# Prelude rework of the graph kernel: fewer key-extraction rounds, key copies split between the Vector and Scalar engines, slot-node work moved past the path flag, merged general-path branches, and parameterised gather rows

A Trainium2 kernel in raw Bass, reviewed for correctness before it was run.

## The reference

~~~python
import numpy as np
import jax
import jax.numpy as jnp
def _softmax(x, axis=-1):
    return jax.nn.softmax(x, axis=axis)
def _gelu(x):
    return jax.nn.gelu(x, approximate=True)
def _silu(x):
    return jax.nn.silu(x)
def _sigmoid(x):
    return jax.nn.sigmoid(x)
def _layernorm(x, axis=-1, eps=1e-05):
    m = jnp.mean(x, axis=axis, keepdims=True)
    v = jnp.var(x, axis=axis, keepdims=True)
    return (x - m) / jnp.sqrt(v + eps)
def _scatter_add(tgt, idx, src, axis=0):
    return tgt.at[idx].add(src)
def _segment_sum(src, seg, n):
    return jax.ops.segment_sum(src, seg, n)
kernel_name = 'mk_gnn_preln_d1_gnn_r64_739004'
def setup_inputs(seed: int=0):
    np.random.seed(seed)
    _w = jnp.asarray
    def _rec_inputs():
        import jax
        import jax.numpy as jnp
        _gk = jax.random.key(seed)
        x = -0.000202 + 1 * jax.random.normal(jax.random.fold_in(_gk, 1), (100000, 128), jnp.float32)
        _s = jax.random.randint(jax.random.fold_in(_gk, 2), (25000,), 0, 100000, jnp.int32)
        _d = jax.random.randint(jax.random.fold_in(_gk, 3), (25000,), 0, 100000, jnp.int32)
        _loop = jnp.arange(100000, dtype=jnp.int32)
        src = jnp.concatenate([_s, _d, _loop])
        dst = jnp.concatenate([_d, _s, _loop])
        _o = jnp.argsort(dst, stable=True)
        src = src[_o]
        dst = dst[_o]
        return (x, src, dst)
    x, src, dst = _rec_inputs()
    def _L0_gnn_setup():
        import jax, jax.numpy as jnp
        import numpy as np
        N_NODES = 50000
        N_EDGES = 12500
        D_IN, D_HID, D_OUT = (128, 256, 128)
        key = jax.random.key(seed)
        ks = jax.random.split(key, 12)
        s = lambda k, fi, fo: jax.random.normal(k, (fi, fo), jnp.float32) * (1.0 / np.sqrt(fi))
        return {'features': jax.random.normal(ks[0], (N_NODES, D_IN), jnp.float32), 'ws0': s(ks[1], D_IN, D_HID), 'wn0': s(ks[2], D_IN, D_HID), 'b0': jnp.zeros((D_HID,), jnp.float32), 'ws1': s(ks[3], D_HID, D_HID), 'wn1': s(ks[4], D_HID, D_HID), 'b1': jnp.zeros((D_HID,), jnp.float32), 'ws2': s(ks[5], D_HID, D_OUT), 'wn2': s(ks[6], D_HID, D_OUT), 'b2': jnp.zeros((D_OUT,), jnp.float32), 'src': jax.random.randint(ks[7], (N_EDGES,), 0, N_NODES, jnp.int32), 'dst': jax.random.randint(ks[8], (N_EDGES,), 0, N_NODES, jnp.int32)}
    _L0_gnn_all = _L0_gnn_setup()
    _L0_gnn_in = {k: v for k, v in _L0_gnn_all.items() if k in ('ws0', 'wn0', 'b0', 'ws1', 'wn1', 'b1', 'ws2', 'wn2', 'b2')}
    del _L0_gnn_all
    return {'x': x, 'src': src, 'dst': dst, 'L0_gnn_ws0': _L0_gnn_in['ws0'], 'L0_gnn_wn0': _L0_gnn_in['wn0'], 'L0_gnn_b0': _L0_gnn_in['b0'], 'L0_gnn_ws1': _L0_gnn_in['ws1'], 'L0_gnn_wn1': _L0_gnn_in['wn1'], 'L0_gnn_b1': _L0_gnn_in['b1'], 'L0_gnn_ws2': _L0_gnn_in['ws2'], 'L0_gnn_wn2': _L0_gnn_in['wn2'], 'L0_gnn_b2': _L0_gnn_in['b2']}
def reference(x, src, dst, L0_gnn_ws0, L0_gnn_wn0, L0_gnn_b0, L0_gnn_ws1, L0_gnn_wn1, L0_gnn_b1, L0_gnn_ws2, L0_gnn_wn2, L0_gnn_b2):
    import jax
    import jax.numpy as jnp
    def _L0_gnn_ref(features, ws0, wn0, b0, ws1, wn1, b1, ws2, wn2, b2, src, dst):
        import jax, jax.numpy as jnp
        import numpy as np
        N_NODES = 50000
        N_EDGES = 12500
        D_IN, D_HID, D_OUT = (128, 256, 128)
        n = features.shape[0]
        deg = jax.ops.segment_sum(jnp.ones_like(src, jnp.float32), dst, num_segments=n)
        inv_deg = jnp.where(deg > 0, 1.0 / jnp.maximum(deg, 1.0), 0.0)[:, None]
        def sage(h, w_self, w_neigh, b):
            agg = jax.ops.segment_sum(h[src], dst, num_segments=n) * inv_deg
            return h @ w_self + agg @ w_neigh + b
        h = jax.nn.relu(sage(features, ws0, wn0, b0))
        h = jax.nn.relu(sage(h, ws1, wn1, b1))
        h = sage(h, ws2, wn2, b2)
        return h
    h = jnp.maximum(_layernorm(x, axis=-1), 0.0)
    x = x + _L0_gnn_ref(h, L0_gnn_ws0, L0_gnn_wn0, L0_gnn_b0, L0_gnn_ws1, L0_gnn_wn1, L0_gnn_b1, L0_gnn_ws2, L0_gnn_wn2, L0_gnn_b2, src, dst)
    return x
_drawn_inputs = setup_inputs
def setup_inputs(seed=0):
    import zlib
    import numpy as np
    out = dict(_drawn_inputs(seed))
    spreads = {'L0_gnn_b0': (0.0, 0.1), 'L0_gnn_b1': (0.0, 0.1), 'L0_gnn_b2': (0.0, 0.1)}
    factors = {}
    for name, (base, spread) in spreads.items():
        noise = np.random.default_rng([zlib.crc32(name.encode()), seed]).standard_normal(out[name].shape)
        drawn = base * np.exp(spread * noise) if base else spread * noise
        out[name] = jnp.asarray(drawn.astype(out[name].dtype))
    for name, factor in factors.items():
        out[name] = (out[name] * factor).astype(out[name].dtype)
    return out
~~~

## The kernel before

This version passed the check below.

Parts that the change does not touch are left out, as marked.

~~~python
import concourse.bass as bass
from concourse import mybir
from contextlib import ExitStack
FP32 = mybir.dt.float32
FP32R = mybir.dt.float32r
I32 = mybir.dt.int32
ALU = mybir.AluOpType
ACT = mybir.ActivationFunctionType
AX = mybir.AxisListType
P = 128
N_NODES = 100000
N_EDGES = 150000
D = 128
H = 256
PAIR = 2 * P
SLOTS = 4
PAIRS = -(-N_NODES // (PAIR * SLOTS)) * SLOTS
NODE_TILES = 2 * PAIRS
SHARED = 2
CHUNKS = 7
ACT_CHUNKS = 4
TRIPLES = -(-NODE_TILES // (3 * SLOTS)) * SLOTS
TP = -(-3 * TRIPLES // CHUNKS)
TILES = CHUNKS * TP
N_ROWS = NODE_TILES * P
N_PAD = 3 * TRIPLES * P
GROUP = 4 * P
GROUPS = N_ROWS // GROUP
ROW = 60
ROWS = N_EDGES // ROW
WIN = 300
SHARED_FROM = SHARED * TRIPLES
SHARED_CHUNK = SHARED_FROM // TP
SHARED_CHUNKS = CHUNKS - SHARED_CHUNK
EP = 125
EW = N_EDGES // EP
SENTINEL = 1 << 20
EPS = 1e-5
ROUNDS = 14
L1_SPLIT = 1
LAYER_MEM = 12600
GE_MEM = 2400
class Step:
    def __init__(self, use, slot, total, looped, slots):
        self.use, self.slot, self.total, self.looped, self.slots = use, slot, total, looped, slots
        self.n = use * slots + slot if not looped or slot else use * slots
        self.half = slot % 2
    def back(self, lag):
# ... lines 49 to 67 left out
def build(nc, x, src, dst, dst_starts, windows, ws0, wn0, b0, ws1, wn1, b1, ws2, wn2, b2, out):
    p_dram = nc.dram_tensor("p_rows", [N_ROWS, H], FP32).ap()
    q_dram = nc.dram_tensor("q_rows", [N_ROWS, H], FP32).ap()
    z_dram = nc.dram_tensor("z_rows", [N_ROWS, D], FP32).ap()
    h0_sums = nc.dram_tensor("h0_sums", [N_ROWS, D], FP32).ap()
    p_sums = nc.dram_tensor("p_sums", [N_ROWS, H], FP32).ap()
    z_sums = nc.dram_tensor("z_sums", [N_ROWS, D], FP32).ap()
    y_dram = nc.dram_tensor("y_rows", [N_PAD, D], FP32).ap()
    degree_dram = nc.dram_tensor("general_degrees", [N_ROWS, 1], FP32).ap()
    src_flat = src.rearrange("(p w) -> p w", w=EW)
    dst_flat = dst.rearrange("(p w) -> p w", w=EW)
    with ExitStack() as ctx:
        def sb(name, shape, dt=FP32):
            return ctx.enter_context(nc.sbuf_tensor(name, shape, dt))
        def sem(name):
            return ctx.enter_context(nc.semaphore(name))
# ... lines 84 to 115 left out
        WIDE = CHUNKS * WIN
# ... lines 117 to 190 left out
        ge_taken = [0]
        def ge_part(rows, width):
            at = ge_taken[0]
            ge_taken[0] += width
# ... lines 195 to 218 left out
        ps_agg, ps_turn = (ctx.enter_context(nc.psum_tensor(f"ps_{k}", [P, 512], FP32)) for k in ("agg", "turn"))
        ps_hid = [ctx.enter_context(nc.psum_tensor(f"ps_hid{i}", [P, 512], FP32)) for i in range(2)]
        ps_out = [ctx.enter_context(nc.psum_tensor(f"ps_out{i}", [P, 1024], FP32)) for i in range(2)]
# ... lines 222 to 228 left out
        w_hi_ready, w_ready = sem("w_hi_ready"), sem("w_ready")
        dst_loaded, starts_loaded, counted = sem("dst_loaded"), sem("starts_loaded"), sem("counted")
        rows_found, win_gathered = sem("rows_found"), sem("win_gathered")
        ranked, loops_found, loops_counted = sem("ranked"), sem("loops_found"), sem("loops_counted")
        shared_made, shared_turned = sem("shared_made"), sem("shared_turned")
        prep = sem("prep")
        keys_ready, keys_taken, keys_turned = sem("keys_ready"), sem("keys_taken"), sem("keys_turned")
        faults_ready, faults_summed, flag_set = sem("faults_ready"), sem("faults_summed"), sem("flag_set")
        rows_made, base_turned = sem("rows_made"), sem("base_turned")
        padding_stored = sem("padding_stored")
        nbr_cleared = sem("nbr_cleared")
        class Layer:
            def __init__(self, n):
# ... lines 242 to 295 left out
        ge_tile_loaded, ge_tile_made, ge_tile_stored = sem("ge_tile_loaded"), sem("ge_tile_made"), sem("ge_tile_stored")
        def pair_rows(table, s):
            return table[bass.ds(s.n * PAIR, PAIR), :].rearrange("(j p) f -> p j f", p=P)
        def triple_rows(table, s):
            return table.rearrange("(j r) f -> r j f", j=3)[bass.ds(s.n * P, P), :, :]
        def all_stored(eng, stored, per_slot):
            for one in stored:
                eng.wait_ge(one, per_slot * 16)
        SLOT_USES = PAIRS // SLOTS
        TRIPLE_USES = TRIPLES // SLOTS
        CHUNK_ORDER = [c for one in zip(range(ACT_CHUNKS, CHUNKS), range(ACT_CHUNKS)) for c in one]
        CHUNK_ORDER += [c for c in range(CHUNKS) if c not in CHUNK_ORDER]
        GENERAL = [(x, h0_sums, D), (p_dram, p_sums, H), (z_dram, z_sums, D)]
        ZERO_ROWS = 4 * P
        block = ctx.enter_context(nc.Block())
        @block.sync
        def _(sp):
            sp.dma_start(starts_b, dst_starts.rearrange("(a n) -> a n", a=1).to_broadcast([TP, ROWS])
                         ).then_inc(starts_loaded, 16)
            sp.dma_start(dst_all[:, :], dst_flat).then_inc(dst_loaded, 16)
            sp.dma_start(dst_next[:, :], dst_flat[1:EP, 0:2]).then_inc(dst_loaded, 16)
            sp.dma_start(b0_col[:, :], b0.rearrange("(m p) -> p m", p=P), allow_slow_non_contiguous=True).then_inc(w_loaded, 16)
            sp.dma_start(weights[:, W0, :], ws0).then_inc(w_loaded, 16)
            sp.dma_start(weights[:, W0 + 1, :], wn0).then_inc(w_loaded, 16)
            w1 = weights[:, W1:W1 + 4, :].rearrange("p (m t) n -> p t m n", t=2)
            sp.dma_start(w1[:, 0], wn1.rearrange("(m p) n -> p m n", p=P)).then_inc(w_loaded, 16)
# ... lines 322 to 328 left out
            sp.dma_start(y_dram[N_ROWS:N_PAD, :].rearrange("(j p) f -> p j f", p=P),
                         ones[:, :].rearrange("p (a f) -> p a f", a=1).to_broadcast([P, 3 * TRIPLES - NODE_TILES, D])
                         ).then_inc(padding_stored, 16)
            def general(pass_no):
                table, sums, width = GENERAL[pass_no]
                with sp.If(sp.value_load(general_flag[0:1, 0:1], min_val=0, max_val=1) != 0):
                    if pass_no == 0:
                        sp.dma_start(src_all[:, :], src_flat).then_inc(ge_loaded, 16)
                        sp.wait_ge(ge_zero_made, 1)
                        sp.dma_start(degree_dram.rearrange("(a p c) o -> a p (c o)", a=1, p=P)[0],
                                     zero_rows[:, 0:NODE_TILES]).then_inc(ge_zeroed, 16)
                        sp.wait_ge(ge_zeroed, 16)
                    done = [1, 1 + GROUPS, 1 + 2 * GROUPS][pass_no]
                    before = [0, 0, NODE_TILES][pass_no]
                    with sp.Fori(0, GROUPS) as i:
                        sp.dma_start(sums[bass.ds(i * ZERO_ROWS, ZERO_ROWS), :]
                                     .rearrange("(p j) f -> p (j f)", p=P),
                                     zero_rows[:, 0:4 * width]).then_inc(ge_zeroed, 16)
                        sp.wait_ge(ge_zeroed, i * 16 + (done + 1) * 16)
                        sp.sem_inc(sp_may_load, 1)
                    sp.sem_inc(ge_cleared, 1)
                    if pass_no > 0:
                        rows, added = [None, (q_dram, p_sums), (y_dram, z_sums)][pass_no]
                        sp.wait_ge(ge_put[pass_no], 16 * EW)
                        with sp.Fori(0, NODE_TILES) as i:
                            tile_rows = bass.ds(i * P, P)
                            sp.dma_start(ge_tile[:, 0:width], rows[tile_rows, :]).then_inc(ge_tile_loaded, 16)
                            sp.dma_start(ge_tile[:, H:H + width], added[tile_rows, :]).then_inc(ge_tile_loaded, 16)
                            sp.wait_ge(ge_tile_made, i + (before + 1))
                            sp.sem_inc(sp_may_load, 1)
                            sp.dma_start(rows[tile_rows, :], ge_tile[:, 0:width]).then_inc(ge_tile_stored, 16)
                            sp.wait_ge(ge_tile_stored, i * 16 + (before * 16 + 16))
                            sp.sem_inc(sp_may_load, 1)
                    if pass_no == 0:
                        sp.wait_ge(ge_put[0], 16 * 2 * EW)
                        sp.dma_start(ge_base[:, :], degree_dram.rearrange("(t p) o -> p (t o)", p=P),
                                     allow_slow_non_contiguous=True
                                     ).then_inc(ge_base_loaded, 16)
            def load_own(layer, table, width, s, freed):
                if not s.live():
                    return
                if s.has(SLOTS):
                    sp.wait_ge(freed, s.back(SLOTS).n + 1)
                    sp.sem_inc(sp_may_load, 1)
                sp.dma_start(own[s.slot][:, :, 0:width], pair_rows(table, s)).then_inc(layer.own_loaded[s.slot], 16)
            def layer0_transfers(s):
                if s.live():
                    if s.has(SLOTS):
                        sp.wait_ge(L0.normed, s.back(SLOTS).n + 1)
                        sp.sem_inc(sp_may_load, 1)
                    sp.dma_start(raw[s.slot][:, 0:2, :], pair_rows(x, s)).then_inc(L0.own_loaded[s.slot], 16)
                t = s.back(9)
                if t.live():
# ... lines 382 to 384 left out
                    sp.dma_start(pair_rows(q_dram, t), q_out[t.slot][:, :, :]).then_inc(L0.stored[t.slot], 16)
            sp.wait_ge(flag_set, 1)
            general(0)
            pipeline(sp, layer0_transfers, PAIRS, 9, rounds=3)
# ... lines 389 to 413 left out
        def _(pool):
            pool.iota(iota_row_i[:, :], pattern=[[1, P]], base=0, channel_multiplier=0).then_inc(iota_made, 1)
            pool.iota(iota_col_i[:, :], pattern=[[0, 1]], base=0, channel_multiplier=1).then_inc(iota_made, 1)
            pool.iota(tile_base_i[:, :], pattern=[[P * TP, CHUNKS]], base=0, channel_multiplier=P
                      ).then_inc(iota_made, 1)
            for q in range(SLOTS):
                pool.memset(raw[q][:, 2:4, :], 0.0).then_inc(nbr_cleared, 1)
            for q in range(2):
                pool.memset(h_nbr[q][:, :, D:D + 2], 1.0).then_inc(nbr_cleared, 1)
            pool.memset(inv_degree[:, NODE_TILES:TILES], 1.0).then_inc(nbr_cleared, 1)
            for n, c in enumerate(CHUNK_ORDER):
                pool.wait_ge(rows_found, n + 1)
                pool.indirect_dma_start(win_mem[0:TP, c * 2 * WIN:(c + 1) * 2 * WIN], None, windows,
                                        bass.IndirectOffsetOnAxis(row_index[:, c:c + 1], axis=0),
                                        bounds_check=ROWS - 1, oob_is_err=False).then_inc(win_gathered, 16)
            limit = pool.alloc_register("last_row")
            pool.reg_mov(limit, N_ROWS - 1)
            last_row = pool.snap(limit)
            def general(pass_no):
                table, sums, width = GENERAL[pass_no]
                with pool.If(pool.value_load(general_flag[0:1, 0:1], min_val=0, max_val=1) != 0):
                    if pass_no == 0:
                        pool.memset(zero_rows[:, :], 0.0).then_inc(ge_zero_made, 1)
                        pool.iota(slot_index[:, :], pattern=[[P, TILES]], base=0, channel_multiplier=1
                                  ).then_inc(ge_index_set, 1)
                    pool.wait_ge(ge_cleared, pass_no + 1)
                    with_degree = pass_no == 0
                    puts = 2 if with_degree else 1
                    with pool.Fori(0, EW) as i:
                        pool.wait_ge(ge_index, i + (pass_no * EW + 1))
                        pool.sem_inc(pool_may_go, 1)
                        pool.indirect_dma_start(ge_msg[:, 0:width], None, table,
                                                bass.IndirectOffsetOnAxis(ge_src[:, :], axis=0),
                                                bounds_check=last_row, oob_is_err=False).then_inc(ge_fetched[pass_no], 16)
                        pool.indirect_dma_start(ge_cur[:, 0:width], None, sums,
                                                bass.IndirectOffsetOnAxis(ge_at[:, :], axis=0),
                                                bounds_check=last_row, oob_is_err=False).then_inc(ge_fetched[pass_no], 16)
                        if with_degree:
                            pool.indirect_dma_start(ge_deg[:, :], None, degree_dram,
                                                    bass.IndirectOffsetOnAxis(ge_at[:, :], axis=0),
                                                    bounds_check=N_ROWS - 1, oob_is_err=False
                                                    ).then_inc(ge_fetched[pass_no], 16)
                        pool.wait_ge(ge_new_ready, i + (pass_no * EW + 1))
                        pool.sem_inc(pool_may_go, 1)
                        pool.indirect_dma_start(sums, bass.IndirectOffsetOnAxis(ge_put_at[:, :], axis=0),
                                                ge_new[:, 0:width], None,
                                                bounds_check=last_row, oob_is_err=False).then_inc(ge_put[pass_no], 16)
                        if with_degree:
                            pool.indirect_dma_start(degree_dram, bass.IndirectOffsetOnAxis(ge_put_at[:, :], axis=0),
                                                    ge_deg_new[:, :], None,
                                                    bounds_check=N_ROWS - 1, oob_is_err=False).then_inc(ge_put[pass_no], 16)
                        pool.wait_ge(ge_put[pass_no], i * (16 * puts) + 16 * puts)
                        pool.sem_inc(pool_may_go, 1)
                    if pass_no == 0:
                        pool.wait_ge(ge_index_set, 1)
            def layer0_gathers(table):
                def step(first):
                    if first.live():
                        if first.has(SLOTS):
                            pool.wait_ge(L0.gathered[first.slot], first.use * 32)
                        pool.tensor_copy(gather_at[first.slot][:, 0:2], slot_index[:, bass.ds(first.n * 2, 2)]
                                         ).then_inc(L0.index_copied, 1)
                    s = first.back(1)
                    if s.live():
                        if s.has(SLOTS):
                            pool.wait_ge(L0.normed, s.back(SLOTS).n + 1)
                        pool.wait_ge(L0.index_copied, s.n + 1)
                        pool.sem_inc(pool_may_go, 1)
                        for j in range(2):
                            pool.indirect_dma_start(raw[s.slot][:, 2 + j, :], None, table,
                                                    bass.IndirectOffsetOnAxis(gather_at[s.slot][:, j:j + 1], axis=0),
                                                    bounds_check=last_row, oob_is_err=False
                                                    ).then_inc(L0.gathered[s.slot], 16)
                pipeline(pool, step, PAIRS, 1)
            def gathers(layer, table, rows_in, freed, width):
                def gather(s):
                    if s.has(SLOTS):
                        pool.wait_ge(freed, s.back(SLOTS).n + 1)
                    pool.wait_ge(layer.index_copied, s.n + 1)
                    pool.sem_inc(pool_may_go, 1)
                    for j in range(2):
                        pool.indirect_dma_start(rows_in[s.slot][:, j, 0:width], None, table,
                                                bass.IndirectOffsetOnAxis(gather_at[s.slot][:, j:j + 1], axis=0),
                                                bounds_check=last_row, oob_is_err=False
                                                ).then_inc(layer.gathered[s.slot], 16)
                pipeline(pool, gather, PAIRS, 0)
            def triple_gathers(s):
                if s.has(SLOTS):
                    pool.wait_ge(L2.summed, s.back(SLOTS).n + 1)
                pool.wait_ge(L2.index_copied, s.n + 1)
                pool.sem_inc(pool_may_go, 1)
                for j in range(SHARED):
                    pool.indirect_dma_start(triple_rows_in[s.slot][:, j, :], None, z_dram,
                                            bass.IndirectOffsetOnAxis(gather_at[s.slot][:, j:j + 1], axis=0),
                                            bounds_check=last_row, oob_is_err=False
                                            ).then_inc(L2.gathered[s.slot], 16)
            pool.wait_ge(flag_set, 1)
            pool.wait_ge(nbr_cleared, SLOTS + 3)
            general(0)
            with pool.If(pool.value_load(general_flag[0:1, 0:1], min_val=0, max_val=1) != 0):
                layer0_gathers(h0_sums)
            with pool.Else():
                layer0_gathers(x)
            for q in range(SLOTS):
                pool.memset(nbr[q][:, :, :], 0.0).then_inc(nbr_cleared, 1)
            pool.wait_ge(nbr_cleared, SLOTS + 3 + SLOTS)
            all_stored(pool, L0.stored, 2 * SLOT_USES)
            general(1)
            gathers(L1, p_dram, nbr, L1.summed, H)
            all_stored(pool, L1.stored, 2 * SLOT_USES)
            general(2)
            pipeline(pool, triple_gathers, TRIPLES, 0)
        @block.scalar
        def _(act):
            act.wait_ge(const_made, 1)
            act.wait_ge(starts_loaded, 16)
            for c in range(ACT_CHUNKS):
                if c:
                    act.wait_ge(counted, c)
                act.activation(scratch_act, starts_b, ACT.Sign, scale=-1.0, bias=from_first[:, c:c + 1],
                               accum_out=below[:, c:c + 1]).then_inc(counted, 1)
            act.wait_ge(w_loaded, 16 * 7)
            act.activation(w_hi[:, :, :], weights[:, :, :], ACT.Copy).then_inc(w_hi_ready, 1)
            act.wait_ge(win_gathered, 16 * CHUNKS)
            act.wait_ge(counted, ACT_CHUNKS)
            act.wait_ge(base_turned, 1)
            for c in range(CHUNKS):
                act.activation(wf_apart[:, c, :], win_dst[:, c, :], ACT.Abs, bias=from_middle[:, c:c + 1]
                               ).then_inc(ranked, 1)
            for c in range(CHUNKS):
                act.activation(wf_rank[:, c, :], win_dst[:, c, :], ACT.Identity, bias=tile_base[:, c:c + 1]
                               ).then_inc(ranked, 1)
            act.wait_ge(loops_found, 1)
            act.activation(wf_next, wf_loop, ACT.Copy, accum_out=loop_count[:, :]).then_inc(loops_counted, 1)
            def flagged():
                return act.value_load(general_flag[0:1, 0:1], min_val=0, max_val=1) != 0
            act.wait_ge(flag_set, 1)
            with act.If(flagged()):
                with act.Fori(0, EW) as i:
                    act.wait_ge(ge_var_ready, i + 1)
                    act.activation(ge_std[:, :], ge_moments[:, 1:2], ACT.Sqrt, bias=eps_col[0:EP, :]
                                   ).then_inc(ge_std_ready, 1)
            def nbr_hi_part(layer, s, tiles, width):
                if not s.live():
                    return
                act.wait_ge(layer.gathered[s.slot], (s.use + 1) * 32)
                if s.has(2):
                    act.wait_ge(layer.summed, s.back(2).n + 1)
                act.activation(nbr_hi[s.half][:, 0:tiles, 0:width], nbr[s.slot][:, 0:tiles, 0:width], ACT.Copy
                               ).then_inc(layer.nbr_hi_ready, 1)
            def layer0(general):
                def step(first):
                    t = first.back(2)
# ... lines 567 to 601 left out
                    if t.live():
# ... lines 603 to 605 left out
                        act.activation(cat_hi[t.half][:, :, :], ps_turn[:, :].rearrange("p (k n) -> p k n", k=2),
                                       ACT.Copy).then_inc(L0.hi_ready, 1)
                    t = first.back(5)
                    if t.live():
                        act.wait_ge(L0.h1_made, t.n + 1)
                        if t.has(2):
                            act.wait_ge(L0.dense_done, t.back(2).n + 1)
                        act.activation(hid_hi[t.half][:, :, :], h1[t.half][:, :, :], ACT.Copy
                                       ).then_inc(L0.h1_hi_ready, 1)
                return step
            act.wait_ge(nbr_cleared, SLOTS + 3)
            with act.If(flagged()):
                pipeline(act, layer0(True), PAIRS, 5)
                act.wait_ge(ge_nodes_off, 1)
            with act.Else():
                pipeline(act, layer0(False), PAIRS, 5)
            def layer1(first):
                if first.live():
                    if first.has(2):
# ... lines 625 to 630 left out
                if first.live():
# ... lines 632 to 634 left out
                    act.activation(select[first.half][:, :, :], distance[first.half][:, :, :], ACT.Relu, scale=-1.0,
                                   bias=ones[:, 0:1]).then_inc(L1.selected, 1)
                t = first.back(5)
                if t.live():
# ... lines 639 to 641 left out
                    act.activation(z_out[t.slot][:, :, :],
                                   l1_out[t.half].rearrange("p (j f) -> p j f", j=2)[:, :, 0:D],
                                   ACT.Copy).then_inc(L1.z_ready, 1)
                t = first.back(3)
                if t.live():
# ... lines 647 to 652 left out
            def layer2(s):
                if s.live():
# ... lines 655 to 663 left out
                    act.activation(triple_select[s.half][:, :, :], triple_distance[s.half][:, :, :], ACT.Relu,
                                   scale=-1.0, bias=ones[:, 0:1]).then_inc(L2.selected, 1)
                u = s.back(3)
                if u.live():
# ... lines 668 to 671 left out
        def _(dve):
# ... lines 673 to 684 left out
            done = [0]
            def own_step(ins):
                done[0] += 1
                ins.then_inc(prep, 1)
# ... lines 689 to 733 left out
            for r in range(ROUNDS):
# ... lines 735 to 739 left out
                if r < ROUNDS - 1:
                    for c in range(CHUNKS):
                        dve.wait_ge(keys_ready, r * CHUNKS + c + 1)
                        dve.match_replace(wf_key[:, c, :], best[c], wf_key[:, c, :], 0.0).then_inc(keys_taken, 1)
            dve.wait_ge(keys_ready, ROUNDS * CHUNKS)
            for j in range(SHARED):
                for q in range(SHARED_CHUNKS):
# ... lines 747 to 750 left out
            dve.tensor_scalar(below[:, :], wf_rank[:, :, WIN - 1], P + 1.0, None, op0=ALU.is_lt)
            dve.wait_ge(loops_counted, 1)
            dve.tensor_tensor(faults[0:TP, 2:3], nodes_total[:, :], loop_count[:, :], ALU.not_equal)
            own_step(dve.reduce_max(faults[0:TP, 4:5], keys[:, :, ROUNDS * 8 - 1], AX.X))
            dve.reduce_sum(faults[0:TP, 3:4], below[:, :], AX.X)
            dve.wait_ge(keys_turned, 1)
            dve.tensor_copy(keys_t[:, 0:4 * TP], l1_turn[0][:, 0:4 * TP])
            own_step(dve.tensor_copy(keys_t[:, 4 * TP:TILES], l1_turn[1][:, 0:(CHUNKS - 4) * TP]))
            dve.tensor_scalar(key_i[:, :], keys_t[:, :], -1.0, None, op0=ALU.add)
            own_step(dve.tensor_scalar(empty_t[:, :], keys_t[:, :], 0.0, -float(SENTINEL), op0=ALU.is_equal,
                                       op1=ALU.mult))
            dve.tensor_scalar(slot_index[:, :], key_i[:, :], 7, None, op0=ALU.logical_shift_right)
            own_step(dve.tensor_scalar(node_i[:, :], key_i[:, :], P - 1, None, op0=ALU.bitwise_and))
            own_step(dve.tensor_tensor(slot_node[:, :], node_i[:, :], empty_t[:, :], ALU.add))
            n_own = SHARED_FROM
            dve.wait_ge(shared_turned, 1)
            skipped = SHARED_FROM - SHARED_CHUNK * TP
            for j in range(SHARED):
                last = dve.tensor_copy(shared_t[:, j * TRIPLES:(j + 1) * TRIPLES],
                                       ps_hid[j][:, skipped:skipped + TRIPLES])
            own_step(last)
            own_step(dve.scalar_tensor_tensor(shared_empty[:, :], keys_t[:, 0:n_own], 0.0, shared_t[:, :],
                                              op0=ALU.is_gt, op1=ALU.mult))
            dve.reduce_max(faults[:, 5:6], shared_empty[:, :], AX.X).then_inc(faults_ready, 1)
            dve.wait_ge(faults_summed, 1)
            own_step(dve.reduce_sum(fault_sum[:, :], ps_out[1][:, 0:8], AX.X))
            dve.tensor_scalar(fast[:, :], fault_sum[:, :], 0.0, None, op0=ALU.is_equal)
            own_step(dve.tensor_scalar(general_flag[:, :], fault_sum[0:1, :], 0.0, None, op0=ALU.is_gt))
            dve.sem_inc(flag_set, 1)
            own_step(dve.tensor_tensor(keys_t[:, 0:n_own], keys_t[:, 0:n_own], shared_t[:, :], ALU.add))
            dve.tensor_scalar(merged_i[:, :], keys_t[:, 0:n_own], -1.0, None, op0=ALU.add)
            dve.tensor_scalar(shared_i[:, :], shared_t[:, :], -1.0, None, op0=ALU.add)
            own_step(dve.tensor_scalar(shared_empty[:, :], shared_t[:, :], 0.0, -float(SENTINEL), op0=ALU.is_equal,
                                       op1=ALU.mult))
            dve.tensor_scalar(triple_index[:, :].rearrange("p (s j) -> p j s", j=SHARED),
                              merged_i[:, :].rearrange("p (j s) -> p j s", j=SHARED), 7, None,
                              op0=ALU.logical_shift_right)
            own_step(dve.tensor_scalar(shared_i[:, :], shared_i[:, :], P - 1, None, op0=ALU.bitwise_and))
            blocks = triple_node[:, :].rearrange("p (s b) -> p b s", b=2 * SHARED)
            dve.tensor_copy(blocks[:, 0:SHARED, :], slot_node[:, 0:n_own].rearrange("p (j s) -> p j s", j=SHARED))
            own_step(dve.tensor_tensor(blocks[:, SHARED:2 * SHARED, :],
                                       shared_i[:, :].rearrange("p (j s) -> p j s", j=SHARED),
                                       shared_empty[:, :].rearrange("p (j s) -> p j s", j=SHARED), ALU.add))
            def general(pass_no):
                table, sums, width = GENERAL[pass_no]
                with dve.If(dve.value_load(general_flag[0:1, 0:1], min_val=0, max_val=1) != 0):
# ... lines 797 to 806 left out
                    with dve.Fori(0, EW) as i:
# ... lines 808 to 827 left out
                        fetches = 3 if with_degree else 2
                        dve.wait_ge(ge_fetched[pass_no], i * (16 * fetches) + 16 * fetches)
                        if pass_no == 0:
                            mine(dve.bn_stats(ge_stats[:, :], ge_msg[:, 0:D]))
                            dve.tensor_tensor(ge_deg_new[:, :], ge_deg[:, :], ge_count[:, :], ALU.add)
                            mine(dve.bn_aggr(ge_moments[:, :], ge_stats[:, :]))
                            dve.sem_inc(ge_var_ready, 1)
                            dve.wait_ge(ge_std_ready, i + 1)
                            mine(dve.reciprocal(ge_rstd[:, :], ge_std[:, :]))
                            mine(dve.scalar_tensor_tensor(ge_shift[:, :], ge_moments[:, 0:1], -1.0, ge_rstd[:, :],
# ... lines 838 to 843 left out
                        dve.tensor_tensor(ge_new[:, 0:width], ps_hid[0][0:EP, 0:width], ge_cur[:, 0:width],
                                          ALU.add).then_inc(ge_new_ready, 1)
                        puts = 2 if with_degree else 1
                        dve.wait_ge(ge_put[pass_no], i * (16 * puts) + 16 * puts)
                    if pass_no > 0:
                        with dve.Fori(0, NODE_TILES) as i:
# ... lines 850 to 853 left out
                            if pass_no == 1:
                                made.then_inc(ge_q_made, 1)
                                dve.tensor_scalar(ge_alone[:, :], ge_base[:, bass.ds(i, 1)], 0.0, None,
                                                  op0=ALU.is_equal).then_inc(ge_q_made, 1)
                                dve.wait_ge(ge_q_made, i * 2 + 2)
                                made = dve.scalar_tensor_tensor(ge_tile[:, 0:width], b1_rows[:, :], ge_alone[:, :],
# ... lines 860 to 862 left out
                    if pass_no == 1:
                        dve.memset(slot_node[:, :], -float(SENTINEL)).then_inc(ge_nodes_off, 1)
                        dve.wait_ge(ge_nodes_off, 1)
                    if with_degree:
                        dve.memset(triple_node[:, :], -float(SENTINEL)).then_inc(ge_nodes_set, 1)
                        dve.wait_ge(ge_base_loaded, 16)
                        dve.wait_ge(ge_index_set, 1)
                        dve.tensor_scalar(base_degree[:, 0:NODE_TILES], ge_base[:, :], 1.0, None, op0=ALU.max)
                        dve.tensor_scalar(slot_node[:, 0:NODE_TILES], ge_base[:, :], 0.0, iota_col[:, :], op0=ALU.mult,
# ... lines 872 to 900 left out
            def layer0(first):
                t = first.back(1)
                if t.live():
# ... lines 904 to 911 left out
                    dve.tensor_tensor(select[t.half][:, :, :],
                                      iota_row[:, :].rearrange("p (a n) -> p a n", a=1).to_broadcast(wide),
                                      slot_node[:, bass.ds(t.n * 2, 2)].rearrange("p (j a) -> p j a", a=1)
                                      .to_broadcast(wide), ALU.is_equal).then_inc(L0.selected, 1)
                    dve.wait_ge(L0.stats_done, t.n + 1)
                u = first.back(3)
# ... lines 918 to 957 left out
                if s.live():
# ... lines 959 to 963 left out
                    dve.scalar_tensor_tensor(agg[s.half][:, :, 0:D], h_own[s.half][:, :, :], fast[:, :],
                                             rows[:, :, 0:D], op0=ALU.mult, op1=ALU.add).then_inc(L0.own_added, 1)
                    dve.scalar_tensor_tensor(degree[s.half][:, :], rows[:, :, D], fast[:, :], base_degree[:, two],
                                             op0=ALU.mult, op1=ALU.add).then_inc(L0.degree_done, 1)
                if t.live():
                    dve.wait_ge(L0.rstd_ready, t.n + 1)
                    dve.scalar_tensor_tensor(shift[t.half][:, :], moments[t.half][:, :, 0], -1.0, rstd[t.half][:, :],
                                             op0=ALU.mult, op1=ALU.mult).then_inc(L0.shift_ready, 1)
                if s.live():
                    dve.wait_ge(L0.degree_done, s.n + 1)
# ... lines 974 to 1049 left out
        def _(pe):
            pe.wait_ge(const_made, 2)
            pe.wait_ge(keys_ready, ROUNDS * CHUNKS)
            for c in range(CHUNKS):
                at = (c % 4) * TP
                last = nc.tensor.matmul(l1_turn[c // 4][:, at:at + TP], keys[:, c, :], ident[0:TP, 0:TP],
                                        is_transpose=True, start=True, stop=True)
            last.then_inc(keys_turned, 1)
            pe.wait_ge(shared_made, 1)
            for j in range(SHARED):
# ... lines 1060 to 1064 left out
            nc.tensor.matmul(ps_out[1][:, 0:8], ones[:, :], faults[:, :], start=True, stop=True
                             ).then_inc(faults_summed, 1)
            def general(pass_no):
                table, sums, width = GENERAL[pass_no]
                with pe.If(pe.value_load(general_flag[0:1, 0:1], min_val=0, max_val=1) != 0):
# ... lines 1070 to 1072 left out
                    with pe.Fori(0, EW) as i:
                        pe.wait_ge(ge_spread, i + (first + 1))
                        nc.tensor.matmul(ps_hid[1][0:EP, 0:EP], ge_dst_b[:, :], ident[0:EP, 0:EP],
                                         is_transpose=True, start=True, stop=True).then_inc(ge_turned, 1)
                        pe.wait_ge(ge_index, i + (first + 1))
                        pe.wait_ge(ge_fetched[pass_no], i * (16 * fetches) + 16 * fetches)
                        if pass_no == 0:
                            pe.wait_ge(ge_msg_ready, i + 1)
                        nc.tensor.matmul(ps_hid[0][0:EP, 0:width], ge_same[:, :], ge_msg[:, 0:width],
                                         start=True, stop=True).then_inc(ge_summed, 1)
                    pe.wait_ge(ge_new_ready, first + EW)
            pe.wait_ge(w_ready, 1)
            pe.wait_ge(flag_set, 1)
            pe.wait_ge(nbr_cleared, SLOTS + 3)
            general(0)
# ... lines 1088 to 1196 left out
INPUTS = ["x", "src", "dst", "dst_starts", "windows", "L0_gnn_ws0", "L0_gnn_wn0", "L0_gnn_b0", "L0_gnn_ws1", "L0_gnn_wn1", "L0_gnn_b1",
          "L0_gnn_ws2", "L0_gnn_wn2", "L0_gnn_b2"]
def kernel(**inputs):
# ... lines 1200 to 1204 left out
    for name in INPUTS:
# ... lines 1206 to 1222 left out
        args.append(nc.dram_tensor(f"in_{name}", a.shape, mybir.dt.from_np(a.dtype), kind="ExternalInput").ap())
    out = nc.dram_tensor("out_rows", (N_PAD, D), FP32, kind="ExternalOutput").ap()
# ... lines 1225 to 1228 left out
~~~

## The change

The change shortens the serial prelude that leads to `flag_set`. It drops one round of eight-key extraction and lets the Scalar engine copy the second half of the transposed keys while the Vector engine copies the first. It also moves work that does not feed the flag to after the flag or into the wait for the PE. An early Sign activation loads the activation table, and the row-start load now finishes before the bulk loads are issued. On Pool and ACT the layer-0 general work moves into one branch per engine, and the gathers take a row count, `SLOT_ROWS`, set to 128.

~~~diff
--- before.py
+++ after.py
@@ -35,9 +35,10 @@
 EP = 125
 EW = N_EDGES // EP
 SENTINEL = 1 << 20
 EPS = 1e-5
-ROUNDS = 14
+ROUNDS = 13
+SLOT_ROWS = P
 L1_SPLIT = 1
 LAYER_MEM = 12600
 GE_MEM = 2400
 class Step:
@@ -231,8 +232,9 @@
         rows_found, win_gathered = sem("rows_found"), sem("win_gathered")
         ranked, loops_found, loops_counted = sem("ranked"), sem("loops_found"), sem("loops_counted")
         shared_made, shared_turned = sem("shared_made"), sem("shared_turned")
         prep = sem("prep")
+        keys_copied = sem("keys_copied")
         keys_ready, keys_taken, keys_turned = sem("keys_ready"), sem("keys_taken"), sem("keys_turned")
         faults_ready, faults_summed, flag_set = sem("faults_ready"), sem("faults_summed"), sem("flag_set")
         rows_made, base_turned = sem("rows_made"), sem("base_turned")
         padding_stored = sem("padding_stored")
@@ -311,8 +313,9 @@
         @block.sync
         def _(sp):
             sp.dma_start(starts_b, dst_starts.rearrange("(a n) -> a n", a=1).to_broadcast([TP, ROWS])
                          ).then_inc(starts_loaded, 16)
+            sp.wait_ge(starts_loaded, 16)
             sp.dma_start(dst_all[:, :], dst_flat).then_inc(dst_loaded, 16)
             sp.dma_start(dst_next[:, :], dst_flat[1:EP, 0:2]).then_inc(dst_loaded, 16)
             sp.dma_start(b0_col[:, :], b0.rearrange("(m p) -> p m", p=P), allow_slow_non_contiguous=True).then_inc(w_loaded, 16)
             sp.dma_start(weights[:, W0, :], ws0).then_inc(w_loaded, 16)
@@ -428,46 +431,48 @@
                                         bounds_check=ROWS - 1, oob_is_err=False).then_inc(win_gathered, 16)
             limit = pool.alloc_register("last_row")
             pool.reg_mov(limit, N_ROWS - 1)
             last_row = pool.snap(limit)
+            def general_sums(pass_no):
+                table, sums, width = GENERAL[pass_no]
+                if pass_no == 0:
+                    pool.memset(zero_rows[:, :], 0.0).then_inc(ge_zero_made, 1)
+                    pool.iota(slot_index[:, :], pattern=[[P, TILES]], base=0, channel_multiplier=1
+                              ).then_inc(ge_index_set, 1)
+                pool.wait_ge(ge_cleared, pass_no + 1)
+                with_degree = pass_no == 0
+                puts = 2 if with_degree else 1
+                with pool.Fori(0, EW) as i:
+                    pool.wait_ge(ge_index, i + (pass_no * EW + 1))
+                    pool.sem_inc(pool_may_go, 1)
+                    pool.indirect_dma_start(ge_msg[:, 0:width], None, table,
+                                            bass.IndirectOffsetOnAxis(ge_src[:, :], axis=0),
+                                            bounds_check=last_row, oob_is_err=False).then_inc(ge_fetched[pass_no], 16)
+                    pool.indirect_dma_start(ge_cur[:, 0:width], None, sums,
+                                            bass.IndirectOffsetOnAxis(ge_at[:, :], axis=0),
+                                            bounds_check=last_row, oob_is_err=False).then_inc(ge_fetched[pass_no], 16)
+                    if with_degree:
+                        pool.indirect_dma_start(ge_deg[:, :], None, degree_dram,
+                                                bass.IndirectOffsetOnAxis(ge_at[:, :], axis=0),
+                                                bounds_check=N_ROWS - 1, oob_is_err=False
+                                                ).then_inc(ge_fetched[pass_no], 16)
+                    pool.wait_ge(ge_new_ready, i + (pass_no * EW + 1))
+                    pool.sem_inc(pool_may_go, 1)
+                    pool.indirect_dma_start(sums, bass.IndirectOffsetOnAxis(ge_put_at[:, :], axis=0),
+                                            ge_new[:, 0:width], None,
+                                            bounds_check=last_row, oob_is_err=False).then_inc(ge_put[pass_no], 16)
+                    if with_degree:
+                        pool.indirect_dma_start(degree_dram, bass.IndirectOffsetOnAxis(ge_put_at[:, :], axis=0),
+                                                ge_deg_new[:, :], None,
+                                                bounds_check=N_ROWS - 1, oob_is_err=False).then_inc(ge_put[pass_no], 16)
+                    pool.wait_ge(ge_put[pass_no], i * (16 * puts) + 16 * puts)
+                    pool.sem_inc(pool_may_go, 1)
+                if pass_no == 0:
+                    pool.wait_ge(ge_index_set, 1)
             def general(pass_no):
-                table, sums, width = GENERAL[pass_no]
                 with pool.If(pool.value_load(general_flag[0:1, 0:1], min_val=0, max_val=1) != 0):
-                    if pass_no == 0:
-                        pool.memset(zero_rows[:, :], 0.0).then_inc(ge_zero_made, 1)
-                        pool.iota(slot_index[:, :], pattern=[[P, TILES]], base=0, channel_multiplier=1
-                                  ).then_inc(ge_index_set, 1)
-                    pool.wait_ge(ge_cleared, pass_no + 1)
-                    with_degree = pass_no == 0
-                    puts = 2 if with_degree else 1
-                    with pool.Fori(0, EW) as i:
-                        pool.wait_ge(ge_index, i + (pass_no * EW + 1))
-                        pool.sem_inc(pool_may_go, 1)
-                        pool.indirect_dma_start(ge_msg[:, 0:width], None, table,
-                                                bass.IndirectOffsetOnAxis(ge_src[:, :], axis=0),
-                                                bounds_check=last_row, oob_is_err=False).then_inc(ge_fetched[pass_no], 16)
-                        pool.indirect_dma_start(ge_cur[:, 0:width], None, sums,
-                                                bass.IndirectOffsetOnAxis(ge_at[:, :], axis=0),
-                                                bounds_check=last_row, oob_is_err=False).then_inc(ge_fetched[pass_no], 16)
-                        if with_degree:
-                            pool.indirect_dma_start(ge_deg[:, :], None, degree_dram,
-                                                    bass.IndirectOffsetOnAxis(ge_at[:, :], axis=0),
-                                                    bounds_check=N_ROWS - 1, oob_is_err=False
-                                                    ).then_inc(ge_fetched[pass_no], 16)
-                        pool.wait_ge(ge_new_ready, i + (pass_no * EW + 1))
-                        pool.sem_inc(pool_may_go, 1)
-                        pool.indirect_dma_start(sums, bass.IndirectOffsetOnAxis(ge_put_at[:, :], axis=0),
-                                                ge_new[:, 0:width], None,
-                                                bounds_check=last_row, oob_is_err=False).then_inc(ge_put[pass_no], 16)
-                        if with_degree:
-                            pool.indirect_dma_start(degree_dram, bass.IndirectOffsetOnAxis(ge_put_at[:, :], axis=0),
-                                                    ge_deg_new[:, :], None,
-                                                    bounds_check=N_ROWS - 1, oob_is_err=False).then_inc(ge_put[pass_no], 16)
-                        pool.wait_ge(ge_put[pass_no], i * (16 * puts) + 16 * puts)
-                        pool.sem_inc(pool_may_go, 1)
-                    if pass_no == 0:
-                        pool.wait_ge(ge_index_set, 1)
-            def layer0_gathers(table):
+                    general_sums(pass_no)
+            def layer0_gathers(table, rows):
                 def step(first):
                     if first.live():
                         if first.has(SLOTS):
                             pool.wait_ge(L0.gathered[first.slot], first.use * 32)
@@ -479,10 +484,10 @@
                             pool.wait_ge(L0.normed, s.back(SLOTS).n + 1)
                         pool.wait_ge(L0.index_copied, s.n + 1)
                         pool.sem_inc(pool_may_go, 1)
                         for j in range(2):
-                            pool.indirect_dma_start(raw[s.slot][:, 2 + j, :], None, table,
-                                                    bass.IndirectOffsetOnAxis(gather_at[s.slot][:, j:j + 1], axis=0),
+                            pool.indirect_dma_start(raw[s.slot][0:rows, 2 + j, :], None, table,
+                                                    bass.IndirectOffsetOnAxis(gather_at[s.slot][0:rows, j:j + 1], axis=0),
                                                     bounds_check=last_row, oob_is_err=False
                                                     ).then_inc(L0.gathered[s.slot], 16)
                 pipeline(pool, step, PAIRS, 1)
             def gathers(layer, table, rows_in, freed, width):
@@ -491,10 +496,10 @@
                         pool.wait_ge(freed, s.back(SLOTS).n + 1)
                     pool.wait_ge(layer.index_copied, s.n + 1)
                     pool.sem_inc(pool_may_go, 1)
                     for j in range(2):
-                        pool.indirect_dma_start(rows_in[s.slot][:, j, 0:width], None, table,
-                                                bass.IndirectOffsetOnAxis(gather_at[s.slot][:, j:j + 1], axis=0),
+                        pool.indirect_dma_start(rows_in[s.slot][0:SLOT_ROWS, j, 0:width], None, table,
+                                                bass.IndirectOffsetOnAxis(gather_at[s.slot][0:SLOT_ROWS, j:j + 1], axis=0),
                                                 bounds_check=last_row, oob_is_err=False
                                                 ).then_inc(layer.gathered[s.slot], 16)
                 pipeline(pool, gather, PAIRS, 0)
             def triple_gathers(s):
@@ -508,13 +513,13 @@
                                             bounds_check=last_row, oob_is_err=False
                                             ).then_inc(L2.gathered[s.slot], 16)
             pool.wait_ge(flag_set, 1)
             pool.wait_ge(nbr_cleared, SLOTS + 3)
-            general(0)
             with pool.If(pool.value_load(general_flag[0:1, 0:1], min_val=0, max_val=1) != 0):
-                layer0_gathers(h0_sums)
+                general_sums(0)
+                layer0_gathers(h0_sums, P)
             with pool.Else():
-                layer0_gathers(x)
+                layer0_gathers(x, SLOT_ROWS)
             for q in range(SLOTS):
                 pool.memset(nbr[q][:, :, :], 0.0).then_inc(nbr_cleared, 1)
             pool.wait_ge(nbr_cleared, SLOTS + 3 + SLOTS)
             all_stored(pool, L0.stored, 2 * SLOT_USES)
@@ -525,8 +530,9 @@
             pipeline(pool, triple_gathers, TRIPLES, 0)
         @block.scalar
         def _(act):
             act.wait_ge(const_made, 1)
+            act.activation(ge_alone[:, :], eps_col[:, :], ACT.Sign)
             act.wait_ge(starts_loaded, 16)
             for c in range(ACT_CHUNKS):
                 if c:
                     act.wait_ge(counted, c)
@@ -544,16 +550,12 @@
                 act.activation(wf_rank[:, c, :], win_dst[:, c, :], ACT.Identity, bias=tile_base[:, c:c + 1]
                                ).then_inc(ranked, 1)
             act.wait_ge(loops_found, 1)
             act.activation(wf_next, wf_loop, ACT.Copy, accum_out=loop_count[:, :]).then_inc(loops_counted, 1)
+            act.wait_ge(keys_turned, 1)
+            act.activation(keys_t[:, 4 * TP:TILES], l1_turn[1][:, 0:(CHUNKS - 4) * TP], ACT.Copy).then_inc(keys_copied, 1)
             def flagged():
                 return act.value_load(general_flag[0:1, 0:1], min_val=0, max_val=1) != 0
-            act.wait_ge(flag_set, 1)
-            with act.If(flagged()):
-                with act.Fori(0, EW) as i:
-                    act.wait_ge(ge_var_ready, i + 1)
-                    act.activation(ge_std[:, :], ge_moments[:, 1:2], ACT.Sqrt, bias=eps_col[0:EP, :]
-                                   ).then_inc(ge_std_ready, 1)
             def nbr_hi_part(layer, s, tiles, width):
                 if not s.live():
                     return
                 act.wait_ge(layer.gathered[s.slot], (s.use + 1) * 32)
@@ -613,9 +615,14 @@
                         act.activation(hid_hi[t.half][:, :, :], h1[t.half][:, :, :], ACT.Copy
                                        ).then_inc(L0.h1_hi_ready, 1)
                 return step
             act.wait_ge(nbr_cleared, SLOTS + 3)
+            act.wait_ge(flag_set, 1)
             with act.If(flagged()):
+                with act.Fori(0, EW) as i:
+                    act.wait_ge(ge_var_ready, i + 1)
+                    act.activation(ge_std[:, :], ge_moments[:, 1:2], ACT.Sqrt, bias=eps_col[0:EP, :]
+                                   ).then_inc(ge_std_ready, 1)
                 pipeline(act, layer0(True), PAIRS, 5)
                 act.wait_ge(ge_nodes_off, 1)
             with act.Else():
                 pipeline(act, layer0(False), PAIRS, 5)
@@ -753,16 +760,12 @@
             dve.tensor_tensor(faults[0:TP, 2:3], nodes_total[:, :], loop_count[:, :], ALU.not_equal)
             own_step(dve.reduce_max(faults[0:TP, 4:5], keys[:, :, ROUNDS * 8 - 1], AX.X))
             dve.reduce_sum(faults[0:TP, 3:4], below[:, :], AX.X)
             dve.wait_ge(keys_turned, 1)
-            dve.tensor_copy(keys_t[:, 0:4 * TP], l1_turn[0][:, 0:4 * TP])
-            own_step(dve.tensor_copy(keys_t[:, 4 * TP:TILES], l1_turn[1][:, 0:(CHUNKS - 4) * TP]))
-            dve.tensor_scalar(key_i[:, :], keys_t[:, :], -1.0, None, op0=ALU.add)
-            own_step(dve.tensor_scalar(empty_t[:, :], keys_t[:, :], 0.0, -float(SENTINEL), op0=ALU.is_equal,
-                                       op1=ALU.mult))
+            own_step(dve.tensor_copy(keys_t[:, 0:4 * TP], l1_turn[0][:, 0:4 * TP]))
+            dve.wait_ge(keys_copied, 1)
+            own_step(dve.tensor_scalar(key_i[:, :], keys_t[:, :], -1.0, None, op0=ALU.add))
             dve.tensor_scalar(slot_index[:, :], key_i[:, :], 7, None, op0=ALU.logical_shift_right)
-            own_step(dve.tensor_scalar(node_i[:, :], key_i[:, :], P - 1, None, op0=ALU.bitwise_and))
-            own_step(dve.tensor_tensor(slot_node[:, :], node_i[:, :], empty_t[:, :], ALU.add))
             n_own = SHARED_FROM
             dve.wait_ge(shared_turned, 1)
             skipped = SHARED_FROM - SHARED_CHUNK * TP
             for j in range(SHARED):
@@ -771,13 +774,17 @@
             own_step(last)
             own_step(dve.scalar_tensor_tensor(shared_empty[:, :], keys_t[:, 0:n_own], 0.0, shared_t[:, :],
                                               op0=ALU.is_gt, op1=ALU.mult))
             dve.reduce_max(faults[:, 5:6], shared_empty[:, :], AX.X).then_inc(faults_ready, 1)
+            own_step(dve.tensor_scalar(empty_t[:, :], keys_t[:, :], 0.0, -float(SENTINEL), op0=ALU.is_equal,
+                                       op1=ALU.mult))
             dve.wait_ge(faults_summed, 1)
             own_step(dve.reduce_sum(fault_sum[:, :], ps_out[1][:, 0:8], AX.X))
             dve.tensor_scalar(fast[:, :], fault_sum[:, :], 0.0, None, op0=ALU.is_equal)
             own_step(dve.tensor_scalar(general_flag[:, :], fault_sum[0:1, :], 0.0, None, op0=ALU.is_gt))
             dve.sem_inc(flag_set, 1)
+            own_step(dve.tensor_scalar(node_i[:, :], key_i[:, :], P - 1, None, op0=ALU.bitwise_and))
+            own_step(dve.tensor_tensor(slot_node[:, :], node_i[:, :], empty_t[:, :], ALU.add))
             own_step(dve.tensor_tensor(keys_t[:, 0:n_own], keys_t[:, 0:n_own], shared_t[:, :], ALU.add))
             dve.tensor_scalar(merged_i[:, :], keys_t[:, 0:n_own], -1.0, None, op0=ALU.add)
             dve.tensor_scalar(shared_i[:, :], shared_t[:, :], -1.0, None, op0=ALU.add)
             own_step(dve.tensor_scalar(shared_empty[:, :], shared_t[:, :], 0.0, -float(SENTINEL), op0=ALU.is_equal,
~~~

## The check

The check is the build for the chip, then a run in the instruction-level simulator with its race detector on. The run must end, and the outputs must be finite and agree with the reference within bounds. The ways it can end:

A. it passes
B. a data race: two accesses to the same memory (SBUF, PSUM or DRAM) that nothing orders, a PSUM bank conflict among them
C. a semaphore race: a wait that different increments can meet, or an increment or clear that is not ordered with a wait and can change what the wait sees
D. deadlock or hang: instructions wait on each other for ever, whether the build finds the cycle, the simulator stops, or the run times out
E. NaN or inf turns up in an output or on the way
F. wrong values: finite, but they differ from the reference by more than the check allows
G. a read of memory that was never written or still holds another tile's data, or an access out of bounds
H. the build refuses the kernel: no space, an operand or instruction that the hardware rules do not allow, or a check of the builder such as low-precision accumulation
I. the chip stops the program with an error

## The review, before the run

**Key copy split, the riskiest ordering.** ACT now writes `keys_t[:, 4 * TP:TILES]` and DVE writes `keys_t[:, 0:4 * TP]`. With TP = 114 these are columns 456..797 and 0..455, which are disjoint. Both engines wait on `keys_turned`. DVE then waits on `keys_copied` before `key_i` reads the whole tile, and its own half is covered by `own_step`.

The two PSUM sources hold 456 and 342 fp32 columns. They cannot both lie wholly in one 512-column bank, so the parallel reads likely do not collide. The PE's next write near them is the `faults` matmul into `ps_out[1]`. It follows `faults_ready`, which DVE raises after `wait_ge(keys_copied, 1)`. Keys stay below 100000·128 + 128, about 12.8M and under 2^24, so an fp32 Copy is exact.

**Deadlock.** ACT raises `loops_counted` before it waits on `keys_turned`. DVE needs `loops_counted` only after all `keys_ready` increments. The PE's transposes need only `keys_ready` = 13·7 = 91 and the constants. There is no cycle. The SP wait on `starts_loaded` depends only on its own DMA.

**Work moved past the flag.** `node_i` and `slot_node` now come after `sem_inc(flag_set, 1)`. Pool reads only `slot_index` early. That tile is written before the flag and is covered by later `own_step` waits. The visible layer-0 reader of `slot_node` is DVE itself. Any ACT use in layer 1 follows many DVE increments, such as `L0.shift_ready`.

`empty_t` reads `keys_t` before the in-place add, and `key_i` is last read before `merged_i` is written. After the flag, on the fast path, SP and Pool first write `raw` and `gather_at`. Pool already clears half of `raw` at the start, so it is unlikely to alias prelude scratch. The remaining doubt is hidden aliasing of `shared_t` with `key_i` or `node_i`.

**ROUNDS 14 to 13.** There are now 104 slots per tile, and a nonzero slot 103 sends the kernel to the general path. Each 128-node tile receives about 64 non-loop edges with sigma 8. The chance of 104 or more is about 3e-6 per tile, or 0.2% over 782 tiles. The split for the third tile of a triple is 52 and 52, still whole. The visible counts and indices all use `ROUNDS`. Columns 104..127 of `keys` must be cleared by code that is left out. A literal 112 there would expose unwritten memory, though the visible style makes that unlikely.

**Warm-up activation, the place that deserves the least trust.** `act.activation(ge_alone[:, :], eps_col[:, :], ACT.Sign)` waits only on `const_made` ≥ 1, while the PE waits for 2. If `eps_col` were set between those two increments, this would be a race or an unwritten read. A `[P, 1]` constant set ahead of the `from_first` column is the natural order.

`ge_alone` is `[P, 1]`, matching `eps_col`. Its visible users are in general pass 1. If its storage overlapped `starts_b` or `dst_all`, the write would race a load. An overlap with `win_mem` would be ordered if `rows_found` follows ACT's `counted`. The default zero bias should be legal.

**Branches.** Pool's single If holds `general_sums(0)` and then the gathers from `h0_sums`, in the same order as the two former Ifs. Passes 1 and 2 still go through `general`. ACT's Sqrt loop moves inside its later If, after `nbr_cleared` ≥ 7. Pool raises that count before any general work, so nothing is held up.

**Gathers.** `SLOT_ROWS` = P, so shapes and the 32-per-use count are unchanged, and no stale rows appear.

**Semaphores and space.** One semaphore is added, `keys_copied`, with one increment and one waiter. `keys_turned` gains a second waiter and no second increment. No buffer grows.

**Same-engine order on DVE.** `key_i`, `empty_t`, `node_i` and `slot_node` each have an `own_step` before their dependants. `reduce_max` into `faults[:, 5:6]` follows the `own_step` on `shared_empty`.

Chances: A 0.73, B 0.10, C 0.01, D 0.02, E 0.01, F 0.04, G 0.05, H 0.03, I 0.01.

Forecast: A

## The result

The version passed the check. It also gave the right result on a Trainium2 chip.

## Which parts matter

Each of these was run through the same check:

- the change without its part at lines 483 to 496 (from `pool.indirect_dma_start(raw[s.slot][:, 2 + j, :], None, table,`) of the kernel before: passed the check
- the change without its part at lines 548 to 618 (from `def flagged():`) of the kernel before: deadlocked ("DeadlockException: Deadlock detected! / simulate(): machine quiescent with 16 timeline(s) still parked — deadlock: /   core 0 I-1380: parked on SemWait { wait: SyncWait { sync_type: semaphore, id: 123, ant_name: Some("flag_set"), wait_mode: sem_ge_imm, wait_value: Some(1), wait_reg: None }, receive_overhead_ns: 4 }")

## Why

**Split key copy.** This adds the one new semaphore, `keys_copied`, and two new waits between engines: ACT on `keys_turned` and DVE on `keys_copied`. ACT runs `act.wait_ge(keys_turned, 1)`, copies `keys_t[:, 4 * TP:TILES]` and raises `keys_copied`. DVE copies `keys_t[:, 0:4 * TP]` after its own wait on `keys_turned`. With TP = 114 and TILES = 798, the writes are columns 456..797 and 0..455, so they do not overlap.

DVE then runs `dve.wait_ge(keys_copied, 1)` before `key_i` reads all of `keys_t`. `own_step` covers DVE's own half. The same wait precedes `then_inc(faults_ready, 1)` in DVE order. Any PE write that waits for `faults_ready` therefore also comes after ACT's PSUM read. Without the wait, `key_i` could read columns that ACT had not yet written.

**Where the increment sits in ACT order.** The run without the part at lines 548 to 618 bears on this. That part starts at `def flagged():`, and the diff inserts ACT's copy directly before that line, so the copy most likely left with it.

The order is then as follows. DVE has `wait_ge(keys_copied, 1)` first and `dve.sem_inc(flag_set, 1)` well after it. ACT has the `loops_counted` activation and then `act.wait_ge(flag_set, 1)`, and nothing raises `keys_copied`. DVE would stop at `keys_copied` and never reach the `flag_set` increment, and no wait on `flag_set` would be met. The printed line shows one wait parked on `flag_set`. It does not print the DVE wait, so that link is read from the code.

Restoring only the old position of the flag wait and the Sqrt loop would still leave `keys_copied` raised before it. That alone should not deadlock (not run). Placing the ACT copy after `act.wait_ge(flag_set, 1)` would make a true cycle: ACT would hold `keys_copied` while waiting for `flag_set`, and DVE the reverse (not run).

**Work moved past the flag.** `node_i` and `slot_node` now follow `sem_inc(flag_set, 1)`. On the fast path Pool copies from `slot_index` after the flag, and that tile is still written before it. The printed layer-0 reader of `slot_node` is DVE itself. `empty_t` reads `keys_t` before the in-place add of `shared_t`; after that add it would have lost some empty marks.

**Thirteen rounds.** The extraction now yields 13·8 = 104 keys per tile. The overflow test `keys[:, :, ROUNDS * 8 - 1]` follows the constant, so a nonzero key 103 sets a fault and selects the general path. A literal 111 there would have tested the wrong column.

**Merged branches.** In Pool, `general_sums(0)` still precedes `layer0_gathers(h0_sums, P)`. ACT's Sqrt loop now follows `wait_ge(nbr_cleared, SLOTS + 3)`. Pool's seven clears (4 + 2 + 1) come before any flag wait in its code, so ACT is not held by general-path work.

**Gather rows.** `SLOT_ROWS = P`, so the slices cover all 128 partitions. Leaving out the part at lines 483 to 496 passed, which agrees that it changes no result.

**Not settled.** Nothing shown says whether the general path ran. The warm-up Sign into `ge_alone` rests on buffers and constants set in lines left out. The passing run raised no race or unwritten read there, but no variant isolates it.

## On a chip

The check counts a PSUM bank conflict among its data races, and it reported none for the two engines' concurrent PSUM reads. The Trainium skill's PSUM page says that ACT and DVE reads of one bank and quadrant at once raise an error and can return wrong data. The chip run gave the right result, but nothing shown gives its speed or says which path it took.

## The review in hindsight

The forecast of A was right, and the step that decided it was the key copy: disjoint columns of `keys_t`, with DVE held by `wait_ge(keys_copied, 1)` before `key_i` and before `faults_ready`.

The deadlock paragraph has one real gap. It says "There is no cycle" after checking `loops_counted` and `keys_ready`, but it never places ACT's new increment against ACT's own `act.wait_ge(flag_set, 1)`. The diff shows the copy ahead of `def flagged():` and the flag wait far below, which is what makes the conclusion true. In the run that deadlocked this producer was most likely absent, so that run bears on whether DVE's wait has a producer, not on where the producer must stand.

The warm-up activation was named as least trusted and caused no failure in this run. The review rightly tied that doubt to storage defined in lines left out.

## What to carry to other kernels

When part of one engine's work moves to another, find the new semaphore's increment in the second engine's code order and check that no wait before it depends on the first engine's later progress. A wait whose increment is missing can show up as a parked wait on a semaphore further down the chain, so trace back from the parked wait to the engine that should raise it. When two engines copy halves of one tile and nothing orders the two copies, check both that the written ranges are disjoint and that the PSUM sources lie in different banks or quadrants.
